# A change to a kernel

A Trainium2 kernel in raw Bass. Each change is traced through the code before it is run; then its result is given, and at the end why.

## The inputs

The reference program's inputs, by name, type and shape:

~~~text
x: float32 [16, 256, 2048]
ctx_1024: float32 [16, 256, 512]
g_xattn: float32 [1]
g_ffn: float32 [1]
L0_xattn_Wq: float32 [256, 256]
L0_xattn_Wk: float32 [256, 256]
L0_xattn_Wv: float32 [256, 256]
L0_xattn_Wskip: float32 [256, 256]
L0_ffn_lora_A: float32 [8, 16, 2048]
L0_ffn_lora_B: float32 [8, 2048, 16]
L0_ffn_W: float32 [2048, 2048]
L0_ffn_bias: float32 [2048]
L0_ffn_lora_weights: float32 [8]
~~~

## The kernel

This version passes the check below. Parts that the changes do not touch are left out, as marked.

~~~python
from contextlib import ExitStack
import concourse.bass as bass
from concourse import mybir
F32 = mybir.dt.float32
F16 = mybir.dt.float16
U32 = mybir.dt.uint32
ALU = mybir.AluOpType
ACT = mybir.ActivationFunctionType
AX = mybir.AxisListType
RMAX = bass.bass_isa.ReduceOp.max
P = 128
EXPONENT = 0x7F800000
TINY = 1e-30
EPS = 1e-5
U_EXP = 10
P_EXP = 14
IN_EXP = 6
GV_EXP = -7
W_EXP = 14
LORA_SCALE = 2.0
def flamingo_kernel(nc, x, ctx_in, g_xattn, g_ffn, wq, wk, wv, wskip, lora_a, lora_b, w, bias,
                    lora_weights, out):
    B, C, N = x.shape
    M = ctx_in.shape[2]
    NADAPT, RANK, D = lora_a.shape
    O = w.shape[0]
    CT = C // P
    MT = M // P
    CH = 512
    NQ = N // CH
    TPC = CH // P
    TPB = N // P
    KT = D // P
    OC = O // CH
    ST = B * C // P
    XPB = CT * NQ
    assert CT == 2 and MT == 4 and NQ == 4 and TPC == 4 and NADAPT * RANK == P
    x1_dram = nc.dram_tensor("x1_scratch", [B, C, N], F32, kind="Internal").ap()
# ... lines 39 to 43 left out
    with ExitStack() as outer:
        def sem(name):
            return outer.enter_context(nc.semaphore(name))
        def keep(name, shape, dt):
            return outer.enter_context(nc.sbuf_tensor(name, shape, dt))
        ident = keep("ident", [P, P], F32)
        xring = keep("xring", [P, 4, D], F32)
        u2 = keep("u2", [P, D], F32)
        bt = keep("bt", [P, O], F32)
        biasg = keep("biasg", [P, O], F32)
        tg = keep("tg", [P, 2], F32)
# ... lines 55 to 68 left out
        s_wstage = [sem(f"s_wstage{i}") for i in range(5)]
        def stage_of(blk):
            return blk % 4 if blk < 12 else (0, 1, 4, 0)[blk - 12]
        def load_w_block(eng, blk):
            oc, db = blk // 4, blk % 4
            src = w[oc * CH:(oc + 1) * CH, db * 512:(db + 1) * 512].rearrange("(t p) d -> p t d", p=P)
            eng.dma_start(w_stage[stage_of(blk)], src).then_inc(s_wstage[stage_of(blk)], 16)
        with ExitStack() as phase:
            def sb(name, shape, dt):
                return phase.enter_context(nc.sbuf_tensor(name, shape, dt))
            def ps(name):
                return phase.enter_context(nc.psum_tensor(name, [P, CH], F32))
# ... lines 81 to 137 left out
            s_tanh = sem("s_tanh")
            s_half = sem("s_half")
            s_biasg = sem("s_biasg")
            s_bias_in = sem("s_bias_in")
# ... lines 142 to 186 left out
            SCANS = O * D // (P * 1024)
            SPB = SCANS // B
            assert SPB == 2
            w_pieces = w.rearrange("o (h d) -> (o h) d", d=1024).rearrange("(n p) d -> n p d", p=P)
            LAG = 7
            def piece(b, par, s, first):
                if first and s < LAG:
                    return None
                q, rest = divmod(s - LAG if s >= LAG else s - LAG + TPB, 2 * CT)
                return (b, par, q, rest // 2, rest % 2) if s >= LAG else (b - 1, 1 - par, q, rest // 2, rest % 2)
            GV = {9: 0, 10: 1, 11: 2, 12: 3}
            def batches(emit, eng):
                emit(0, 0, True, False)
                with eng.Fori(0, (B - 2) // 2) as i:
                    emit(2 * i + 1, 1, False, False)
                    emit(2 * i + 2, 0, False, False)
                emit(B - 1, (B - 1) % 2, False, True)
            with nc.Block() as block:
                @block.sync
                def _(sp):
                    def store_x1(b, par, q, ct, n):
                        sp.wait_ge(s_x1, n + 1)
                        sp.dma_start(x1_rows[b, :, ct, q * CH:(q + 1) * CH],
                                     xb[:, par, ct, q * CH:(q + 1) * CH]).then_inc(s_x1_stored[q], 16)
                    def load_x(b, par, q):
                        sp.dma_start(xb[:, par, :, q * CH:(q + 1) * CH], x_rows[b, :, :, q * CH:(q + 1) * CH]
                                     ).then_inc(s_x_in[par][q], 16)
                    for i, t in enumerate((wq, wk, wv, wskip)):
                        sp.dma_start(w_nat[:, i, :, :], t.rearrange("(t p) c -> p t c", p=P)
                                     ).then_inc(s_w_in[i // 2], 16)
                    sp.dma_start(ctxr[:, :, :], ctx_rows[0, :, :, :]).then_inc(s_ctx_in, 16)
                    sp.dma_start(gates[:, 0:1], g_xattn.rearrange("(a n) -> a n", a=1).to_broadcast([P, 1])
                                 ).then_inc(s_gates_in, 16)
                    sp.dma_start(gates[:, 1:2], g_ffn.rearrange("(a n) -> a n", a=1).to_broadcast([P, 1])
                                 ).then_inc(s_gates_in, 16)
                    for q in range(NQ):
                        load_x(0, 0, q)
                    sp.dma_start(biasg[:, :], bias.rearrange("(a n) -> a n", a=1).to_broadcast([P, O])
                                 ).then_inc(s_bias_in, 16)
                    def load_ffn_weights():
                        sp.dma_start(a_nat, lora_a.rearrange("n r d -> (n r) d")).then_inc(s_lora_in, 16)
                        for n in range(NADAPT):
                            sp.dma_start(coef[n * RANK:(n + 1) * RANK, :],
                                         lora_weights[n:n + 1].rearrange("(a n) -> a n", a=1).to_broadcast([RANK, 1])
                                         ).then_inc(s_lora_in, 16)
                        load_w_block(sp, 0)
                        load_w_block(sp, 1)
                        load_w_block(sp, 2)
                        for n in range(NADAPT):
                            sp.dma_start(b_nat[:, :, n, :], lora_b[n].rearrange("(p t) r -> p t r", p=P)
                                         ).then_inc(s_lora_in, 16)
                    def emit(b, par, first, last):
                        if not last:
                            sp.wait_ge(s_ctxl, b + 1)
                            sp.dma_start(ctxr[:, :, :], ctx_rows[b + 1, :, :, :]).then_inc(s_ctx_in, 16)
                        for q in range(NQ):
                            if not first and q >= 2:
                                for ct in range(CT):
                                    store_x1(b - 1, 1 - par, q, ct, XPB * (b - 1) + CT * q + ct)
                            if not last:
                                if not first:
                                    sp.wait_ge(s_x1_stored[q], 16 * CT * b)
                                load_x(b + 1, 1 - par, q)
                        if first:
                            load_ffn_weights()
                        for q in range(2):
                            for ct in range(CT):
                                store_x1(b, par, q, ct, XPB * b + CT * q + ct)
                    batches(emit, sp)
                    for q in (2, 3):
                        for ct in range(CT):
                            store_x1(B - 1, (B - 1) % 2, q, ct, XPB * (B - 1) + CT * q + ct)
                    for q in range(NQ):
                        sp.wait_ge(s_x1_stored[q], 16 * CT * B)
                @block.gpsimd
                def _(pool):
                    nc.gpsimd.memset(ident[:, :], 0.0).then_inc(s_ident0, 1)
                    nc.gpsimd.memset(minus_half[:, :], -0.5).then_inc(s_half, 1)
                    pool.wait_ge(s_ident0, 1)
                    nc.gpsimd.affine_select(out=ident[:, :], in_=ident[:, :], compare_op=ALU.not_equal, fill=1.0,
                                            base=0, pattern=[[-1, P]], channel_multiplier=1).then_inc(s_ident, 1)
                    def rstd_of(b, par):
                        pool.wait_ge(s_vare, b + 1)
                        nc.gpsimd.tensor_tensor(rstd[:, par, :], vare[:, :], minus_half[:, 0:CT],
                                                ALU.pow).then_inc(s_rstd, 1)
                    def u_low(b, q):
                        for ct in range(CT):
                            pool.wait_ge(s_uh, 8 * b + 2 * q + ct + 1)
                            cols = slice(q * CH, (q + 1) * CH)
                            nc.gpsimd.tensor_tensor(ul[:, ct, cols], u32[:, ct, :], uh[:, ct, cols],
                                                    ALU.subtract).then_inc(s_ul, 1)
                    def ctx_max(b):
                        pool.wait_ge(s_cmax, b + 1)
                        nc.gpsimd.tensor_tensor(idle_pool[:, :], minus_half[:, 0:1], minus_half[:, 1:2], ALU.add)
                        nc.gpsimd.partition_all_reduce(cmaxa[:, :], cmax[:, :], P, RMAX).then_inc(s_cmaxa, 1)
                    pool.wait_ge(s_half, 1)
                    ctx_max(0)
                    pool.wait_ge(s_wmax, 3)
                    nc.gpsimd.partition_all_reduce(wmaxa[:, :], wmax[:, :], P, RMAX).then_inc(s_wmaxa, 1)
                    rstd_of(0, 0)
                    u_low(0, 0)
                    u_low(0, 1)
                    pool.wait_ge(s_bias_in, 16)
                    pool.wait_ge(s_tanh, 1)
                    nc.gpsimd.tensor_scalar(biasg[:, :], biasg[:, :], tg[:, 1:2], None, ALU.mult).then_inc(s_biasg, 1)
                    def emit(b, par, first, last):
                        if not last:
                            ctx_max(b + 1)
                        u_low(b, 2)
                        u_low(b, 3)
                        if not last:
                            rstd_of(b + 1, 1 - par)
                            u_low(b + 1, 0)
                            u_low(b + 1, 1)
                    batches(emit, pool)
                    pool.wait_ge(s_fmax, 3)
                    nc.gpsimd.partition_all_reduce(fmaxa[:, :], fmax[:, :], P, RMAX).then_inc(s_fmaxa, 1)
                @block.scalar
                def _(act):
                    act.wait_ge(s_gates_in, 32)
                    nc.scalar.activation(tg[:, :], gates[:, :], ACT.Tanh).then_inc(s_tanh, 1)
                    def ctx_high(b):
                        act.wait_ge(s_csc, 4 * b + 4)
                        nc.scalar.activation(ctxh[:, :, :], ctxr[:, :, :], ACT.Copy,
                                             scale=cscale[:, 0:1]).then_inc(s_ctxh, 1)
                    def gv_high(b, par, k):
                        act.wait_ge(s_gv_ps, 4 * b + k + 1)
                        dst = gh[:, par, k, :] if k < 2 else \
                            vh[:, par, 2 * k - 4:2 * k - 2, :].rearrange("p t c -> p (t c)")
                        nc.scalar.activation(dst, ps_gv[k][:, :], ACT.Copy, scale=2.0 ** GV_EXP).then_inc(s_gvh, 1)
                    def u_high(b, q, free):
                        if free is not None:
                            act.wait_ge(s_skip, free)
                        for ct in range(CT):
                            act.wait_ge(s_u32, 8 * b + 2 * q + ct + 1)
                            nc.scalar.activation(uh[:, ct, q * CH:(q + 1) * CH], u32[:, ct, :],
                                                 ACT.Copy).then_inc(s_uh, 1)
# ... lines 324 to 333 left out
                    def exp_tile(b, par, s, first):
                        j = TPB * b + s
                        act.wait_ge(s_nbias, j + 1)
                        if not (first and s < 4):
                            act.wait_ge(s_t, j - 3)
                        nc.scalar.activation(pf[:, s % 4, :], ps_e[s % 2][:, :], ACT.Exp,
                                             bias=nbias[:, s % 4:s % 4 + 1], scale=e_scale[:, par:par + 1],
                                             accum_out=rsum[:, s % 4:s % 4 + 1]).then_inc(s_exp, 1)
                    def p_high(j, s):
                        act.wait_ge(s_t, j + 1)
                        nc.scalar.activation(pth[:, (s // TPC) % 2, :, (s % TPC) * P:(s % TPC + 1) * P],
                                             ps_t[s % 2][:, :].rearrange("p (t n) -> p t n", t=MT),
                                             ACT.Copy, scale=2.0 ** P_EXP).then_inc(s_pth, 1)
                    def p_normalise(j, s):
                        act.wait_ge(s_rinv, j + 1)
                        nc.scalar.activation(pf[:, s % 4, :], pf[:, s % 4, :], ACT.Copy,
                                             scale=rinv[:, s % 4:s % 4 + 1]).then_inc(s_pn, 1)
                    def load_piece(n, i):
                        act.dma_start(wscan[:, i, :], w_pieces[n, :, :]).then_inc(s_scan_in[i], 16)
                    def scan(b, i, final):
                        n = SPB * b + i
                        if not final:
                            if not (isinstance(n, int) and n == 0):
                                act.wait_ge(s_scanned, n)
                            load_piece(n + 1, 1 - i)
                        act.wait_ge(s_scan_in[i], 16 * (b + 1))
                        nc.scalar.activation(wjunk[:, :], wscan[:, i, :], ACT.Abs,
                                             accum_out=wabs[:, bass.ds(n, 1)]).then_inc(s_scanned, 1)
                    load_piece(0, 0)
                    def emit(b, par, first, last):
                        for s in range(TPB):
                            if not last and s - 1 in GV:
                                gv_high(b + 1, 1 - par, GV[s - 1])
                            exp_tile(b, par, s, first)
                            if not (first and s < 1):
                                p_normalise(TPB * b + s - 1, (s - 1) % TPB)
                            if not (first and s < 2):
                                p_high(TPB * b + s - 2, (s - 2) % TPB)
                            if s == 2:
                                u_high(b, 2, None if first else XPB * b - 2)
                            if s == 6:
                                u_high(b, 3, None if first else XPB * b)
                            if not last and s == 5:
                                ctx_high(b + 1)
                            if not last and s == 13:
                                u_high(b + 1, 0, XPB * b + 2)
                            if not last and s == 14:
                                u_high(b + 1, 1, XPB * b + 4)
                            if s in (4, 11):
                                scan(b, 0 if s == 4 else 1, last and s == 11)
# ... lines 384 to 388 left out
                def _(dve):
                    def stats_of(b, par, q, ct):
                        if ct == 0:
                            dve.wait_ge(s_x_in[par][q], 8 * (b - par) + 16)
                        nc.vector.bn_stats(stats[:, ct, q, :], xb[:, par, ct, q * CH:(q + 1) * CH]
                                           ).then_inc(s_stats, 1)
                    def aggregate(b, par):
                        dve.wait_ge(s_stats, 8 * (b + 1))
                        nc.vector.tensor_copy(idle_dve[:, :], minus_half[:, 0:1])
                        for ct in range(CT):
                            nc.vector.bn_aggr(mv[:, ct, :], stats[:, ct, :, :].rearrange("p q s -> p (q s)")
                                              ).then_inc(s_aggr, 1)
                        dve.wait_ge(s_aggr, 2 * (b + 1))
                        nc.vector.tensor_copy(mean[:, par, :], mv[:, :, 0]).then_inc(s_mean, 1)
                        nc.vector.tensor_scalar(vare[:, :], mv[:, :, 1], EPS, 2.0 ** (-2 * U_EXP),
                                                ALU.add, ALU.mult).then_inc(s_vare, 1)
                    def normalise(b, par, q):
                        if q == 0:
                            dve.wait_ge(s_rstd, b + 1)
                            dve.wait_ge(s_mean, b + 1)
                        for ct in range(CT):
                            n = 8 * b + 2 * q + ct
                            if not (isinstance(n, int) and n < 2):
                                dve.wait_ge(s_ul, n - 1)
                            nc.vector.tensor_scalar(u32[:, ct, :], xb[:, par, ct, q * CH:(q + 1) * CH],
                                                    mean[:, par, ct:ct + 1], rstd[:, par, ct:ct + 1],
                                                    ALU.subtract, ALU.mult).then_inc(s_u32, 1)
                    def ctx_absmax(b):
                        dve.wait_ge(s_ctx_in, 16 * (b + 1))
                        nc.vector.tensor_reduce(cmax[:, :], ctxr[:, :, :], AX.XY, ALU.max,
                                                apply_absolute_value=True).then_inc(s_cmax, 1)
                    def power_of_two(dst, rec, scale, src, exponent, sem_, base):
                        nc.vector.tensor_scalar(rec, src, TINY, None, ALU.max).then_inc(sem_, 1)
                        dve.wait_ge(sem_, base + 1)
                        nc.vector.tensor_scalar(dst.bitcast(U32), rec.bitcast(U32), EXPONENT, None,
                                                ALU.bitwise_and).then_inc(sem_, 1)
                        dve.wait_ge(sem_, base + 2)
                        nc.vector.reciprocal(rec, dst).then_inc(sem_, 1)
                        dve.wait_ge(sem_, base + 3)
                        nc.vector.tensor_scalar(scale, rec, 2.0 ** exponent, None, ALU.mult).then_inc(sem_, 1)
                    def ctx_scale(b, par):
                        dve.wait_ge(s_cmaxa, b + 1)
                        power_of_two(cpow[:, :], crec[:, :], cscale[:, :], cmaxa[:, :], IN_EXP, s_csc, 4 * b)
                        nc.vector.tensor_tensor(e_scale[:, par:par + 1], cpow[:, :], c_exp[:, :], ALU.mult
                                                ).then_inc(s_escale, 1)
                    def attention_scale(b, par):
                        dve.wait_ge(s_csc, 4 * b + 2)
                        nc.vector.tensor_tensor(a_att[:, par:par + 1], cpow[:, :], c_att[:, :], ALU.mult
                                                ).then_inc(s_a_att, 1)
                    def ctx_low(b):
                        dve.wait_ge(s_ctxh, b + 1)
                        dve.wait_ge(s_csc, 4 * b + 4)
                        nc.vector.scalar_tensor_tensor(
                            out=ctxl[:, :, :].rearrange("p t m -> p (t m)"), in0=ctxr[:, :, :].rearrange("p t m -> p (t m)"),
                            scalar=cscale[:, 0:1], in1=ctxh[:, :, :].rearrange("p t m -> p (t m)"),
                            op0=ALU.mult, op1=ALU.subtract).then_inc(s_ctxl, 1)
                    def gv_low(b, par, k):
                        dve.wait_ge(s_gvh, 4 * b + k + 1)
                        dst, hi = (gl[:, par, k, :], gh[:, par, k, :]) if k < 2 else \
                            (vl[:, par, 2 * k - 4:2 * k - 2, :].rearrange("p t c -> p (t c)"),
                             vh[:, par, 2 * k - 4:2 * k - 2, :].rearrange("p t c -> p (t c)"))
                        nc.vector.scalar_tensor_tensor(out=dst, in0=ps_gv[k][:, :], scalar=2.0 ** GV_EXP, in1=hi,
                                                       op0=ALU.mult, op1=ALU.subtract).then_inc(s_gv, 1)
                    def row_max(b, par, s):
                        j = TPB * b + s
                        dve.wait_ge(s_energy, j + 1)
                        nc.vector.tensor_reduce(nmax[:, s % 4:s % 4 + 1], ps_e[s % 2][:, :], AX.X, ALU.max,
                                                negate=True).then_inc(s_nmax, 1)
                        if s == 0:
                            dve.wait_ge(s_escale, b + 1)
                        dve.wait_ge(s_nmax, j + 1)
                        nc.vector.tensor_tensor(nbias[:, s % 4:s % 4 + 1], nmax[:, s % 4:s % 4 + 1],
                                                e_scale[:, par:par + 1], ALU.mult).then_inc(s_nbias, 1)
                    def row_sum(j, s):
                        dve.wait_ge(s_exp, j + 1)
                        nc.vector.reciprocal(rinv[:, s % 4:s % 4 + 1], rsum[:, s % 4:s % 4 + 1]).then_inc(s_rinv, 1)
                    def p_low(j, s):
                        dve.wait_ge(s_pth, j + 1)
                        cols = slice((s % TPC) * P, (s % TPC + 1) * P)
                        nc.vector.scalar_tensor_tensor(out=ptl[:, (s // TPC) % 2, :, cols],
                                                       in0=ps_t[s % 2][:, :].rearrange("p (t n) -> p t n", t=MT),
                                                       scalar=2.0 ** P_EXP, in1=pth[:, (s // TPC) % 2, :, cols],
                                                       op0=ALU.mult, op1=ALU.subtract).then_inc(s_ptl, 1)
                    def add_piece(what):
                        b, par, q, ct, is_att = what
                        x1 = xb[:, par, ct, q * CH:(q + 1) * CH]
                        n = XPB * b + CT * q + ct
                        if not is_att:
                            dve.wait_ge(s_skip, n + 1)
                            nc.vector.scalar_tensor_tensor(out=x1, in0=ps_s[ct][:, :], scalar=a_skip[:, 0:1],
                                                           in1=x1, op0=ALU.mult, op1=ALU.add).then_inc(s_skip_add, 1)
                        else:
                            dve.wait_ge(s_att, n + 1)
# ... lines 482 to 484 left out
                            nc.vector.scalar_tensor_tensor(out=x1, in0=ps_a[ct][:, :], scalar=a_att[:, par:par + 1],
                                                           in1=x1, op0=ALU.mult, op1=ALU.add).then_inc(s_x1, 1)
                    dve.wait_ge(s_half, 1)
                    ctx_absmax(0)
# ... lines 489 to 500 left out
                    for i in range(3):
                        dve.wait_ge(s_wth, i + 1)
                        nc.vector.scalar_tensor_tensor(
                            out=wtl[:, i, :, :].rearrange("p t c -> p (t c)"),
                            in0=ps_wt[i][:, :], scalar=wscale[:, i:i + 1],
                            in1=wth[:, i, :, :].rearrange("p t c -> p (t c)"),
                            op0=ALU.mult, op1=ALU.subtract).then_inc(s_wtl, 1)
                    for q in range(1, NQ):
                        for ct in range(CT):
# ... lines 510 to 527 left out
                    def emit(b, par, first, last):
                        for s in range(TPB):
                            j = TPB * b + s
                            if s - 1 in GV:
                                if last:
                                    bt_quarter(GV[s - 1])
                                else:
                                    gv_low(b + 1, 1 - par, GV[s - 1])
                            row_max(b, par, s)
                            if not (first and s < 1):
                                row_sum(j - 1, (s - 1) % TPB)
                            if not (first and s < 3):
                                p_low(j - 3, (s - 3) % TPB)
                            if s > 0 and piece(b, par, s - 1, first):
                                add_piece(piece(b, par, s - 1, first))
                            elif s == 0 and not first:
                                add_piece(piece(b - 1, 1 - par, TPB - 1, False))
                            if s == 2:
                                normalise(b, par, 2)
                            if s == 6:
                                normalise(b, par, 3)
                            if not last:
                                if s == 2:
                                    ctx_absmax(b + 1)
                                if s == 4:
                                    ctx_scale(b + 1, 1 - par)
                                if s == 5:
                                    ctx_low(b + 1)
                                if s == LAG + 1:
                                    attention_scale(b + 1, 1 - par)
                                if s in STATS:
                                    stats_of(b + 1, 1 - par, STATS[s], 0)
                                    stats_of(b + 1, 1 - par, STATS[s], 1)
                                if s == 12:
                                    aggregate(b + 1, 1 - par)
                                if s == 13:
                                    normalise(b + 1, 1 - par, 0)
                                if s == 14:
                                    normalise(b + 1, 1 - par, 1)
                            elif s == 5:
                                dve.wait_ge(s_lora_in, 16 * (1 + 2 * NADAPT))
                                max_of_lora(0, a_nat)
                            elif s == 14:
                                dve.wait_ge(s_gv, 4 * B + 4)
                                max_of_lora(1, bt[:, :])
                            elif s == 15:
                                dve.wait_ge(s_scanned, SCANS)
                                nc.vector.tensor_reduce(fmax[:, 2:3], wabs[:, :], AX.X, ALU.max).then_inc(s_fmax, 1)
                    def bt_quarter(k):
                        dve.wait_ge(s_gv_ps, 4 * B + k + 1)
                        nc.vector.tensor_scalar(
                            bt[:, :].rearrange("q (p t) -> q t p", t=KT)[:, 4 * k:4 * k + 4, :],
                            ps_gv[k][:, :].rearrange("q (t p) -> q t p", t=4), coef[:, 0:1], LORA_SCALE,
                            ALU.mult, ALU.mult).then_inc(s_gv, 1)
                    def max_of_lora(i, t):
                        nc.vector.tensor_reduce(fmax[:, i:i + 1], t, AX.X, ALU.max,
                                                apply_absolute_value=True).then_inc(s_fmax, 1)
                    def ffn_scale():
                        dve.wait_ge(s_fmaxa, 1)
                        nc.vector.tensor_tensor(fbound[:, 0:1], fmaxa[:, 0:1], fmaxa[:, 1:2], ALU.mult).then_inc(s_fsc, 1)
                        dve.wait_ge(s_fsc, 1)
                        nc.vector.scalar_tensor_tensor(out=fbound[:, 1:2], in0=fbound[:, 0:1], scalar=float(P),
                                                       in1=fmaxa[:, 2:3], op0=ALU.mult, op1=ALU.add).then_inc(s_fsc, 1)
                        dve.wait_ge(s_fsc, 2)
                        power_of_two(fpow[:, :], frec[:, :], fscale[:, :], fbound[:, 1:2], W_EXP, s_fsc, 2)
                        nc.vector.tensor_scalar(a_ffn[:, :], fpow[:, :], tg[:, 1:2], 2.0 ** (-U_EXP - W_EXP),
                                                ALU.mult, ALU.mult).then_inc(s_fsc, 1)
                    STATS = {3: 0, 6: 1, 9: 2, 11: 3}
                    batches(emit, dve)
# ... lines 597 to 605 left out
                def _(pe):
                    def split_product(dst, terms, finish):
                        ops = [(lo_l if k == 2 else hi_l, lo_r if k == 1 else hi_r)
                               for (hi_l, lo_l), (hi_r, lo_r) in terms for k in range(3)]
                        for n, (lhs, rhs) in enumerate(ops):
                            ins = nc.tensor.matmul(dst, lhs, rhs, start=n == 0, stop=n == len(ops) - 1)
                        if finish is not None:
                            ins.then_inc(finish, 1)
# ... lines 614 to 646 left out
                    def energy(b, par, s, first):
                        j = TPB * b + s
                        if s % TPC == 0:
                            pe.wait_ge(s_ul, 8 * b + 2 * (s // TPC) + 2)
                        if s == 0:
                            pe.wait_ge(s_gv, 4 * b + 2)
                        if not (first and s < 2):
                            pe.wait_ge(s_exp, j - 1)
                        split_product(ps_e[s % 2][:, :],
                                      [((uh[:, k, s * P:(s + 1) * P], ul[:, k, s * P:(s + 1) * P]),
                                        (gh[:, par, k, :], gl[:, par, k, :])) for k in range(CT)], s_energy)
                    def transpose_p(j, s):
                        pe.wait_ge(s_pn, j + 1)
                        if not (isinstance(j, int) and j < 2):
                            pe.wait_ge(s_ptl, j - 1)
                        for mt in range(MT):
                            ins = nc.tensor.transpose(ps_t[s % 2][:, mt * P:(mt + 1) * P],
                                                      pf[:, s % 4, mt * P:(mt + 1) * P], ident[:, :])
                        ins.then_inc(s_t, 1)
                    def transpose_lora_b(k):
                        if k == 0:
                            pe.wait_ge(s_lora_in, 16 * (1 + 2 * NADAPT))
                        for t in range(4):
                            ins = nc.tensor.transpose(ps_gv[k][:, t * P:(t + 1) * P],
                                                      b_nat[:, 4 * k + t, :, :].rearrange("p n r -> p (n r)"),
                                                      ident[:, :])
                        ins.then_inc(s_gv_ps, 1)
                    def sum_piece(what, first):
# ... lines 675 to 683 left out
                        else:
                            pe.wait_ge(s_x1 if is_att else s_skip_add, n - 1)
                        if not is_att:
                            split_product(ps_s[ct][:, :],
# ... lines 688 to 694 left out
                        split_product(ps_a[ct][:, :],
                                      [((vh[:, par, m, rows], vl[:, par, m, rows]),
                                        (pth[:, q % 2, m, :], ptl[:, q % 2, m, :])) for m in range(MT)], s_att)
                    def emit(b, par, first, last):
                        for s in range(TPB):
                            energy(b, par, s, first)
                            if s in GV:
                                k = GV[s]
                                pe.wait_ge(s_x1 if k % 2 else s_skip_add, XPB * b + k // 2 + 1)
                                if last:
                                    transpose_lora_b(k)
                                else:
                                    g_or_v(b + 1, 1 - par, k)
                            if piece(b, par, s, first):
                                sum_piece(piece(b, par, s, first), first)
                            if not (first and s < 2):
                                transpose_p(TPB * b + s - 2, (s - 2) % TPB)
# ... lines 712 to 716 left out
        with ExitStack() as phase:
            def sb(name, shape, dt):
                return phase.enter_context(nc.sbuf_tensor(name, shape, dt))
            def ps(name):
                return phase.enter_context(nc.psum_tensor(name, [P, CH], F32))
# ... lines 722 to 728 left out
            GROUPS = P // 32
            ps_w = [ps(f"ps_w{i}") for i in range(4)]
            ps_f = [ps(f"ps_f{i}") for i in range(OC)]
            w_stage.append(u2t[:, 1, :, :, :].rearrange("p h t n -> p (h t n)").bitcast(F32)
                           .rearrange("p (t d) -> p t d", t=4))
            def turned(r):
                return u2t[:, r % 2, :, :, :].rearrange("p h t n -> p (h t n)").bitcast(F32)
            s_unit = sem("s_unit")
# ... lines 737 to 744 left out
            s_u2 = sem("s_u2")
            s_xbias = sem("s_xbias")
            s_turned = sem("s_turned")
            s_spread = sem("s_spread")
            s_u2h = sem("s_u2h")
            s_u2l = sem("s_u2l")
            s_f = sem("s_f")
            s_out = sem("s_out")
            def rows_part(k):
                return u2[:, :].rearrange("p (j t n) -> p t j n", j=GROUPS, t=KT)[:, 4 * k:4 * k + 4, :, :]
            def split_part(r, lo, k):
                return u2t[:, r % 2, lo, 4 * k:4 * k + 4, :].rearrange("p t (j n) -> p t j n", j=GROUPS)
            ROWS_AT = {10: 0, 11: 1, 12: 2, 13: 3}
            def row_tiles(emit, eng):
                for r in range(4):
                    emit(r, 0, r, r == 0, False)
                with eng.Fori(1, ST // 4 - 1) as i:
                    for r in range(4):
                        emit(4 * i + r, i, r, False, False)
                for r in range(4):
                    emit(ST - 4 + r, ST // 4 - 1, r, False, r == 3)
            with nc.Block() as block:
                @block.sync
                def _(sp):
                    def load_row(i, r):
                        sp.dma_start(xring[:, r, :], x1_tiles[i, :, :]).then_inc(s_row_in[r], 16)
                    def spread(i, r):
                        sp.wait_ge(s_turned, i + 1)
                        for j in range(GROUPS):
                            for g in range(GROUPS):
                                sp.dma_start(u2[g * 32:(g + 1) * 32, j * CH:(j + 1) * CH],
                                             turned(r)[j * 32:(j + 1) * 32, g * CH:(g + 1) * CH]
                                             ).then_inc(s_spread, 16)
                    load_w_block(sp, 3)
                    load_w_block(sp, 14)
                    for blk in range(4, 14):
                        sp.wait_ge(s_unit, 4 * (blk - 3))
                        load_w_block(sp, blk)
                    sp.wait_ge(s_unit, 4 * 11)
                    load_row(0, 0)
                    sp.wait_ge(s_unit, 4 * 13)
                    load_w_block(sp, 15)
                    spread(0, 0)
                    sp.wait_ge(s_unit, OC * KT)
                    load_row(1, 1)
                    load_row(2, 2)
                    def emit(i, f, r, first, last):
                        if not (isinstance(i, int) and i + 3 >= ST):
                            if not first:
                                sp.wait_ge(s_out_stored, 16 * i)
                            load_row(i + 3, (r + 3) % 4)
                        if not last:
                            spread(i + 1, r + 1)
                        if last:
                            for oc in range(OC):
                                sp.wait_ge(s_out, OC * i + oc + 1)
                                sp.dma_start(out_tiles[i, :, oc * CH:(oc + 1) * CH],
                                             xring[:, r, oc * CH:(oc + 1) * CH]).then_inc(s_out_stored, 16)
                        else:
                            sp.wait_ge(s_out, OC * (i + 1))
                            sp.dma_start(out_tiles[i, :, :], xring[:, r, :]).then_inc(s_out_stored, 16)
                    row_tiles(emit, sp)
                    sp.wait_ge(s_out_stored, 16 * (ST - 1 + OC))
                @block.gpsimd
                def _(pool):
                    def prepare(i, r):
                        pool.wait_ge(s_vare2, i + 1)
                        nc.gpsimd.tensor_tensor(rstd2[:, :], vare2[:, :], minus_half[:, 0:1],
                                                ALU.pow).then_inc(s_rstd2, 1)
                        pool.wait_ge(s_u2, i + 1)
                        nc.gpsimd.tensor_tensor(xring[:, r, :], xring[:, r, :], biasg[:, :],
                                                ALU.add).then_inc(s_xbias, 1)
                    def emit(i, f, r, first, last):
                        if not last:
                            prepare(i + 1, (r + 1) % 4)
                    prepare(0, 0)
                    row_tiles(emit, pool)
                @block.scalar
                def _(act):
                    def w_high(oc, kt):
                        act.wait_ge(s_unit, KT * oc + kt + 1)
                        nc.scalar.activation(wh[:, bass.ds(KT * oc + kt, 1), :], ps_w[kt % 4][:, None, :],
                                             ACT.Copy, scale=fscale[:, 0:1]).then_inc(s_wh, 1)
                    def u2_high(i, r, ks):
                        for k in ks:
                            if k == 0:
                                act.wait_ge(s_spread, 16 * GROUPS * GROUPS * (i + 1))
                            nc.scalar.activation(split_part(r, 0, k), rows_part(k), ACT.Copy).then_inc(s_u2h, 1)
                    def emit(i, f, r, first, last):
                        if not last:
                            u2_high(i + 1, r + 1, range(4))
                    with act.Fori(0, OC - 1) as oc:
                        for kt in range(KT):
                            w_high(oc, kt)
                    for kt in range(KT):
                        w_high(OC - 1, kt)
                        if kt in ROWS_AT:
                            u2_high(0, 0, [ROWS_AT[kt]])
                    row_tiles(emit, act)
                @block.vector
                def _(dve):
                    def row_stats(i, f, r, qs):
                        if qs[0] == 0:
                            dve.wait_ge(s_row_in[r], 16 * (f + 1))
                        for q in qs:
                            nc.vector.bn_stats(stats2[:, q, :], xring[:, r, q * CH:(q + 1) * CH]).then_inc(s_stats2, 1)
                    def row_aggregate(i):
                        dve.wait_ge(s_stats2, 4 * (i + 1))
                        nc.vector.tensor_copy(idle_dve[:, :], minus_half[:, 0:1])
                        nc.vector.bn_aggr(mv2[:, :], stats2[:, :, :].rearrange("p q s -> p (q s)")).then_inc(s_aggr2, 1)
                        dve.wait_ge(s_aggr2, i + 1)
                        nc.vector.tensor_scalar(vare2[:, :], mv2[:, 1:2], EPS, 2.0 ** (-2 * U_EXP),
                                                ALU.add, ALU.mult).then_inc(s_vare2, 1)
                    def row_normalise(i, r):
                        dve.wait_ge(s_rstd2, i + 1)
                        if isinstance(i, int) and i == 0:
                            dve.wait_ge(s_unit, KT * (OC - 1))
                        else:
                            dve.wait_ge(s_u2l, 4 * i)
                        nc.vector.tensor_scalar(
                            u2[:, :].rearrange("p (g t a) -> p t g a", g=GROUPS, t=KT),
                            xring[:, r, :].rearrange("p (t g a) -> p t g a", g=GROUPS, t=KT),
                            mv2[:, 0:1], rstd2[:, 0:1], ALU.subtract, ALU.mult).then_inc(s_u2, 1)
                        dve.wait_ge(s_u2, i + 1)
                        if not (isinstance(i, int) and i < 2):
                            dve.wait_ge(s_f, OC * (i - 1))
                        nc.vector.transpose(turned(r), u2[:, :]).then_inc(s_turned, 1)
                    def u2_low(i, r, ks):
                        for k in ks:
                            dve.wait_ge(s_u2h, 4 * i + k + 1)
                            nc.vector.tensor_tensor(split_part(r, 1, k), rows_part(k), split_part(r, 0, k),
                                                    ALU.subtract).then_inc(s_u2l, 1)
                    def finish(i, r, oc):
                        dve.wait_ge(s_f, OC * i + oc + 1)
                        if oc == 0:
                            dve.wait_ge(s_xbias, i + 1)
                        o = xring[:, r, oc * CH:(oc + 1) * CH]
                        nc.vector.scalar_tensor_tensor(out=o, in0=ps_f[oc][:, :], scalar=a_ffn[:, 0:1], in1=o,
                                                       op0=ALU.mult, op1=ALU.add).then_inc(s_out, 1)
                    def w_low(oc, kt):
                        dve.wait_ge(s_wh, KT * oc + kt + 1)
                        n = bass.ds(KT * oc + kt, 1)
                        nc.vector.scalar_tensor_tensor(
                            out=wl[:, n, :], in0=ps_w[kt % 4][:, None, :], scalar=fscale[:, 0:1],
                            in1=wh[:, n, :], op0=ALU.mult, op1=ALU.subtract).then_inc(s_wl, 1)
                    with dve.Fori(0, OC - 1) as oc:
                        for kt in range(KT):
                            w_low(oc, kt)
                    for kt in range(KT):
                        w_low(OC - 1, kt)
                        if kt < 2:
                            row_stats(0, 0, 0, (2 * kt, 2 * kt + 1))
                        if kt == 2:
                            row_aggregate(0)
                        if kt == 3:
                            row_normalise(0, 0)
                        if kt in ROWS_AT:
                            u2_low(0, 0, [ROWS_AT[kt]])
                    def emit(i, f, r, first, last):
                        if not last:
                            row_stats(i + 1, f + (1 if r == 3 else 0), (r + 1) % 4, range(4))
                            row_aggregate(i + 1)
                            row_normalise(i + 1, (r + 1) % 4)
                        finish(i, r, 0)
                        if not last:
                            u2_low(i + 1, r + 1, (0, 1))
                        finish(i, r, 1)
                        if not last:
                            u2_low(i + 1, r + 1, (2, 3))
                        finish(i, r, 2)
                        finish(i, r, 3)
                    row_tiles(emit, dve)
                @block.tensor
                def _(pe):
                    def unit(oc, kt):
                        stage = stage_of(4 * (OC - 1) + kt // 4) if isinstance(oc, int) and oc == OC - 1 else kt // 4
                        if kt % 4 == 0:
                            if isinstance(oc, int) and oc == OC - 1:
                                pe.wait_ge(s_wstage[stage], 16 * {12: 4, 13: 4, 14: 1, 15: 5}[12 + kt // 4])
                            else:
                                pe.wait_ge(s_wstage[stage], 16 * (oc + 1))
                        if not (isinstance(oc, int) and oc == 0 and kt < 4):
                            pe.wait_ge(s_wl, KT * oc + kt - 3)
                        for t in range(4):
                            nc.tensor.matmul(ps_w[kt % 4][:, t * P:(t + 1) * P],
                                             w_stage[stage][:, t, (kt % 4) * P:(kt % 4 + 1) * P],
                                             ident[:, :], is_transpose=True, start=t == 0, stop=False)
                        nc.tensor.matmul(ps_w[kt % 4][:, :], a_nat[:, kt * P:(kt + 1) * P],
                                         bt[:, bass.ds(CH * oc, CH)], start=False, stop=True).then_inc(s_unit, 1)
                    for kt in range(KT):
                        unit(0, kt)
                    with pe.Fori(1, OC - 1) as oc:
                        for kt in range(KT):
                            unit(oc, kt)
                    def product(i, r, oc):
                        if oc == 0:
                            pe.wait_ge(s_u2l, 4 * (i + 1))
                        if isinstance(i, int) and i == 0:
                            pe.wait_ge(s_wl, KT * (oc + 1))
                        if not (isinstance(i, int) and i == 0):
                            pe.wait_ge(s_out, OC * (i - 1) + oc + 1)
                        for kt in range(KT):
                            hi, lo = u2t[:, r % 2, 0, kt, :], u2t[:, r % 2, 1, kt, :]
                            n = oc * KT + kt
                            nc.tensor.matmul(ps_f[oc][:, :], hi, wh[:, n, :], start=kt == 0, stop=False)
                            nc.tensor.matmul(ps_f[oc][:, :], hi, wl[:, n, :], start=False, stop=False)
                            ins = nc.tensor.matmul(ps_f[oc][:, :], lo, wh[:, n, :], start=False,
                                                   stop=kt == KT - 1)
                        ins.then_inc(s_f, 1)
                    for kt in range(KT):
                        unit(OC - 1, kt)
                    def emit(i, f, r, first, last):
                        for oc in range(OC):
                            product(i, r, oc)
                    row_tiles(emit, pe)
_INS = ["x", "ctx_1024", "g_xattn", "g_ffn", "L0_xattn_Wq", "L0_xattn_Wk", "L0_xattn_Wv", "L0_xattn_Wskip",
        "L0_ffn_lora_A", "L0_ffn_lora_B", "L0_ffn_W", "L0_ffn_bias", "L0_ffn_lora_weights"]
def kernel(**inputs):
# ... lines 963 to 968 left out
    for name in _INS:
        a = _np.ascontiguousarray(inputs[name])
        arrays[f"in_{name}"] = a
        args.append(nc.dram_tensor(f"in_{name}", a.shape, _mybir.dt.from_np(a.dtype), kind="ExternalInput").ap())
    args.append(nc.dram_tensor("out_0", inputs["x"].shape, _mybir.dt.float32, kind="ExternalOutput").ap())
# ... lines 974 to 977 left out
~~~

## The check

Each version is built for the chip and then run in the instruction-level simulator with its race detector on. The run must end, and the outputs must be finite and agree with the reference within bounds. A version can fail by a data race, a semaphore race, a deadlock, NaN or inf, wrong values, a read of memory that it has not written, or a refusal by the build. The simulator fills memory that was never written with NaN and refuses most reads of bytes that still belong to an earlier tile.

## Change 1, to the kernel above

~~~diff
--- before.py
+++ after.py
@@ -221,22 +221,23 @@
                                  ).then_inc(s_gates_in, 16)
                     for q in range(NQ):
                         load_x(0, 0, q)
-                    sp.dma_start(biasg[:, :], bias.rearrange("(a n) -> a n", a=1).to_broadcast([P, O])
-                                 ).then_inc(s_bias_in, 16)
                     def load_ffn_weights():
                         sp.dma_start(a_nat, lora_a.rearrange("n r d -> (n r) d")).then_inc(s_lora_in, 16)
                         for n in range(NADAPT):
                             sp.dma_start(coef[n * RANK:(n + 1) * RANK, :],
                                          lora_weights[n:n + 1].rearrange("(a n) -> a n", a=1).to_broadcast([RANK, 1])
                                          ).then_inc(s_lora_in, 16)
-                        load_w_block(sp, 0)
-                        load_w_block(sp, 1)
-                        load_w_block(sp, 2)
                         for n in range(NADAPT):
                             sp.dma_start(b_nat[:, :, n, :], lora_b[n].rearrange("(p t) r -> p t r", p=P)
                                          ).then_inc(s_lora_in, 16)
+                        for blk in range(3):
+                            load_w_block(sp, blk)
+                        sp.dma_start(biasg[:, :], bias.rearrange("(a n) -> a n", a=1).to_broadcast([P, O])
+                                     ).then_inc(s_bias_in, 16)
                     def emit(b, par, first, last):
-                        if not last:
+                        if last:
+                            load_ffn_weights()
+                        else:
                             sp.wait_ge(s_ctxl, b + 1)
                             sp.dma_start(ctxr[:, :, :], ctx_rows[b + 1, :, :, :]).then_inc(s_ctx_in, 16)
                         for q in range(NQ):
@@ -247,8 +248,6 @@
                                 if not first:
                                     sp.wait_ge(s_x1_stored[q], 16 * CT * b)
                                 load_x(b + 1, 1 - par, q)
-                        if first:
-                            load_ffn_weights()
                         for q in range(2):
                             for ct in range(CT):
                                 store_x1(b, par, q, ct, XPB * b + CT * q + ct)
@@ -286,9 +285,6 @@
                     rstd_of(0, 0)
                     u_low(0, 0)
                     u_low(0, 1)
-                    pool.wait_ge(s_bias_in, 16)
-                    pool.wait_ge(s_tanh, 1)
-                    nc.gpsimd.tensor_scalar(biasg[:, :], biasg[:, :], tg[:, 1:2], None, ALU.mult).then_inc(s_biasg, 1)
                     def emit(b, par, first, last):
                         if not last:
                             ctx_max(b + 1)
@@ -299,6 +295,9 @@
                             u_low(b + 1, 0)
                             u_low(b + 1, 1)
                     batches(emit, pool)
+                    pool.wait_ge(s_bias_in, 16)
+                    pool.wait_ge(s_tanh, 1)
+                    nc.gpsimd.tensor_scalar(biasg[:, :], biasg[:, :], tg[:, 1:2], None, ALU.mult).then_inc(s_biasg, 1)
                     pool.wait_ge(s_fmax, 3)
                     nc.gpsimd.partition_all_reduce(fmaxa[:, :], fmax[:, :], P, RMAX).then_inc(s_fmaxa, 1)
                 @block.scalar
@@ -754,7 +753,7 @@
                 return u2[:, :].rearrange("p (j t n) -> p t j n", j=GROUPS, t=KT)[:, 4 * k:4 * k + 4, :, :]
             def split_part(r, lo, k):
                 return u2t[:, r % 2, lo, 4 * k:4 * k + 4, :].rearrange("p t (j n) -> p t j n", j=GROUPS)
-            ROWS_AT = {10: 0, 11: 1, 12: 2, 13: 3}
+            ROWS_AT = {13: (0,), 14: (1,), 15: (2, 3)}
             def row_tiles(emit, eng):
                 for r in range(4):
                     emit(r, 0, r, r == 0, False)
@@ -769,9 +768,11 @@
                     def load_row(i, r):
                         sp.dma_start(xring[:, r, :], x1_tiles[i, :, :]).then_inc(s_row_in[r], 16)
                     def spread(i, r):
-                        sp.wait_ge(s_turned, i + 1)
-                        for j in range(GROUPS):
-                            for g in range(GROUPS):
+                        early = [(0, 0), (0, 1), (1, 0), (1, 1)]
+                        for half in range(2):
+                            sp.wait_ge(s_turned, 2 * i + half + 1)
+                            for j, g in [(j, g) for j in range(GROUPS) for g in range(GROUPS)
+                                         if ((j, g) in early) == (half == 0)]:
                                 sp.dma_start(u2[g * 32:(g + 1) * 32, j * CH:(j + 1) * CH],
                                              turned(r)[j * 32:(j + 1) * 32, g * CH:(g + 1) * CH]
                                              ).then_inc(s_spread, 16)
@@ -839,7 +840,7 @@
                     for kt in range(KT):
                         w_high(OC - 1, kt)
                         if kt in ROWS_AT:
-                            u2_high(0, 0, [ROWS_AT[kt]])
+                            u2_high(0, 0, ROWS_AT[kt])
                     row_tiles(emit, act)
                 @block.vector
                 def _(dve):
@@ -865,10 +866,14 @@
                             u2[:, :].rearrange("p (g t a) -> p t g a", g=GROUPS, t=KT),
                             xring[:, r, :].rearrange("p (t g a) -> p t g a", g=GROUPS, t=KT),
                             mv2[:, 0:1], rstd2[:, 0:1], ALU.subtract, ALU.mult).then_inc(s_u2, 1)
-                        dve.wait_ge(s_u2, i + 1)
-                        if not (isinstance(i, int) and i < 2):
+                    def row_turn(i, r, halves):
+                        if halves[0] == 0:
+                            dve.wait_ge(s_u2, i + 1)
+                        if halves[0] == 0 and not (isinstance(i, int) and i < 2):
                             dve.wait_ge(s_f, OC * (i - 1))
-                        nc.vector.transpose(turned(r), u2[:, :]).then_inc(s_turned, 1)
+                        for h in halves:
+                            half = slice(h * D // 2, (h + 1) * D // 2)
+                            nc.vector.transpose(turned(r)[:, half], u2[:, half]).then_inc(s_turned, 1)
                     def u2_low(i, r, ks):
                         for k in ks:
                             dve.wait_ge(s_u2h, 4 * i + k + 1)
@@ -894,17 +899,20 @@
                         w_low(OC - 1, kt)
                         if kt < 2:
                             row_stats(0, 0, 0, (2 * kt, 2 * kt + 1))
+                        if kt == 1:
+                            row_aggregate(0)
                         if kt == 2:
-                            row_aggregate(0)
-                        if kt == 3:
                             row_normalise(0, 0)
+                        if kt in (3, 5):
+                            row_turn(0, 0, (kt // 2 - 1,))
                         if kt in ROWS_AT:
-                            u2_low(0, 0, [ROWS_AT[kt]])
+                            u2_low(0, 0, ROWS_AT[kt])
                     def emit(i, f, r, first, last):
                         if not last:
                             row_stats(i + 1, f + (1 if r == 3 else 0), (r + 1) % 4, range(4))
                             row_aggregate(i + 1)
                             row_normalise(i + 1, (r + 1) % 4)
+                            row_turn(i + 1, r + 1, (0, 1))
                         finish(i, r, 0)
                         if not last:
                             u2_low(i + 1, r + 1, (0, 1))
~~~

### Trace

1. The hunks, in order.
 - SP phase 1: the `biasg` load, the three `load_w_block` calls and the LoRA loads move. All go into `load_ffn_weights()`, now called first thing in `emit` when `last`. Semaphores `s_bias_in`, `s_lora_in`, `s_wstage[0..2]`.
 - Pool phase 1: the `biasg` multiply moves from before `batches` to after it, with its waits on `s_bias_in` and `s_tanh`.
 - `ROWS_AT` becomes `{13: (0,), 14: (1,), 15: (2, 3)}`.
 - SP `spread`: 16 DMAs in two groups, with `s_turned` targets `2*i+half+1`.
 - ACT and DVE: `u2_high` and `u2_low` take the tuples of `ROWS_AT`.
 - DVE: the transpose becomes `row_turn`, in two column halves of `u2` and `turned(r)`.
 - DVE prologue: aggregate at kt 1, normalise at kt 2, halves at kt 3 and 5. `emit` calls `row_turn(i + 1, r + 1, (0, 1))`.

2. Sizes. `KT` is D/128, and the index `ROWS_AT` keys and `4*k:4*k+4` with k up to 3 give KT = 16, D = 2048. `GROUPS` is 4, `CH` 512, and `s_unit` reaches OC*KT = 64 with OC = 4. `turned(r)` is 2*16*128 fp16, which is 8192 bytes, or 2048 fp32 columns.

3. Do the late LoRA loads reach their readers? Readers printed: DVE at last s==5 waits `s_lora_in` at 16*(1+2*NADAPT); PE `transpose_lora_b(0)` waits the same total. The loads number 1 + NADAPT + NADAPT, so the total is exact and no partial count is awaited. `bt_quarter` reads `coef` after `s_gv_ps` from those transposes. SP issues them at the start of the last emit with no wait of its own beyond those of batch B-2, none of which depends on LoRA data. No cycle. The targets `a_nat`, `coef`, `b_nat` and the stages were filled during the first batch before, so nothing printed uses them in another role between that batch and the last one. DVE's left-out prologue lines are not visible here.

4. Weight blocks 0, 1 and 2 increment `s_wstage[0..2]` once each before phase 2 starts. PE's `unit(0, 0)` waits `s_wstage[0]` at 16, and stages 1 and 2 likewise. Block 4 into stage 0 is issued only after `s_unit` 4, which already implies the 16. Two DMAs in flight on one of these semaphores cannot arise. Order preserved by `sp.wait_ge(s_unit, 4 * (blk - 3))`.

5. Bias path. DMA writes `biasg`, then `pool.wait_ge(s_bias_in, 16)`, `pool.wait_ge(s_tanh, 1)`, multiply, `s_biasg`. Could Pool block here while somebody needs it? All `ctx_max`, `rstd_of` and `u_low` calls have been issued by then; what remains is `fmaxa`, needed by `ffn_scale` only. SP issues the bias before any `store_x1` wait of the last batch, so the wait resolves. Does a waiter on `s_biasg` sit in an early place? None is printed; the waiter, if there is one, lies in left-out lines. A wait at the end of the phase would still be met.

6. Reader of `biasg` in phase 2: Pool `prepare(0, 0)`. It follows `nc.Block()` end and waits on `s_vare2` and `s_u2`. `partition_all_reduce` stands between the multiply and `prepare(0, 0)` and touches only `fmax` and `fmaxa`. Harmless.

7. Removed from Pool's start: the `s_tanh` wait. Did other engines inherit order on `tg` through Pool? `a_ffn` reads `tg` at the end of phase 1 in `ffn_scale`, after `s_fmaxa` ≥ 1, and Pool reaches that increment only after the moved `s_tanh` wait. The computation of `c_att` is in left-out lines and is not guessed.

8. `spread`, memory. Half 0 of the transpose reads `u2[:, 0:1024]` and writes `turned[:, 0:1024]`. VectorE transposes independent 32x32 blocks, so cutting at column 1024 alters no block. Early pairs (j, g) in {0,1}x{0,1} read `turned` columns g*512.. below 1024, written by half 0. They write `u2` columns j*512.. below 1024, read by half 0 only. Half 1, possibly in flight, reads `u2[:, 1024:2048]` and writes `turned[:, 1024:2048]`: disjoint on both sides. The remaining 12 pairs wait for count 2*i+2. A late pair such as (2, 0) reads early `turned` columns but writes `u2` column 1024, which half 1 has read by then. Pair (0, 2) reads `turned` column 1024, also ready. If early had contained (0,2) this would race; it does not.

9. `s_turned` values: row 0 gives 1, 2; row 5 gives 11, 12 and the waits are 2*5+1 = 11 and 12; row ST-1 gives 2*ST. Each half increments once on one FIFO engine, so the counts fit. `s_spread` still gets 4+12 = 16 DMAs of 16, 256 per row, matched by `16 * GROUPS * GROUPS * (i + 1)`. Only the full count of a row is awaited, and the next row's DMAs cannot start before `row_normalise` saw `s_u2l` 4*i, later than the previous wait. No borrowed increments.

10. `row_turn` waits. Prologue: kt 3 gives 3//2-1 = 0, kt 5 gives 1. Half 0 waits `s_u2` 1; half 1 comes later on the same queue after that wait, so `u2` is visible. For row 1, (0, 1): one wait, two transposes. Row 2 waits `s_f` 4*(2-1) = 4, product of row 0 done, before rewriting slot 0. In `emit` r+1 may be 4, and `turned` takes 4 % 2 = 0, parity of i+1. Correct.

11. Overwrite of `turned` by `u2_high`: it writes `u2t` slot r%2 after all 256 of the row's spread count. All reads are finished.

12. Prologue order. kt 0: bn_stats 0, 1; kt 1: 2, 3, then aggregate waits `s_stats2` 4. kt 2: normalise waits `s_rstd2` 1 (Pool needs only `s_vare2` 1) and `s_unit` 48. The w_low(3, 2) just before already needed unit 51. So overwriting `u2`, even if it is stage 3 (block 11, units up to 48), is safe.

13. Deadlock in the last weight group? SP: row 0 load at unit 44, block 15 at unit 52, then spread waits `s_turned` 1 and 2. Unit 52 needs `s_wl` 48 only. DVE reaches kt 5 after unit 54, which needs `s_wl` 50; its blocks 12 and 13 were loaded on units 36 and 40. DVE's kt 2 stop depends on the row 0 load, issued after unit 44. Then ACT at kt 13 waits spread 256, after w_high(3, 13); DVE w_low(3, 13) passes and waits `s_u2h` 1. ACT kt 14 needs unit 63, which needs `s_wl` 59, already met. kt 15: unit 64 needs 60 by `KT * oc + kt - 3`. `u2_low` with (2, 3) follows `u2_high` 3 and 4. No ring closes.

14. Slot 1 of `u2t` is also stage 4 (block 14, units 57..60). `row_turn(1, 1, ...)` comes after w_low(3, 15), hence after unit 64. Both halves are covered.

15. New operands: fp32 [128, 1024] SBUF transpose, contiguous, dimensions multiples of 32, both operands starting at partition 0. No new tensor, so no space question.

16. Weighing. No printed fault. The riskiest new access is the early spread writing `u2[:, 0:1024]` while half 1 may run; `((j, g) in early) == (half == 0)` with the column split closes it. What remains open are unseen waiters on `s_biasg` and unseen early readers of LoRA data. A pass is expected; a deadlock would be the likeliest failure if one existed.

Verdict before the run: it passes the check (chance of passing: 88 in 100).

### Result

The version passed the check.

## Why change 1 passed

A near version failed with a data race:

~~~text
RaceCondition: Single-core race (core 0)
WRITE(u2) without proper synchronization with prior op READ(u2) which is DVE instruction #1899, but this WRITE is only synchronized with DVE instructions through #1896. The current op is SDMA packets on HWDGE queue of SP (qSPDynamicHW) engines 0,1,2,3,4,5,6,7,8,9,10,11,12,13,14,15 (#251 on engine 0).
Prior Instruction I-5310 : DVE StreamTranspose out=[dt.float32@u2t_set+1024:[[4096, 128], [1, 1024]]] in=[dt.float32@u2_set+1024:[[2048, 128], [1, 1024]]]  update:S[s_turned]++1
[cut]
~~~

From that version to this one (the hunks that bear on the fault; 5 others are left out):

~~~diff
--- before.py
+++ after.py
@@ -770,8 +769,9 @@
                         sp.dma_start(xring[:, r, :], x1_tiles[i, :, :]).then_inc(s_row_in[r], 16)
                     def spread(i, r):
-                        for g in range(GROUPS):
-                            if g % 2 == 0:
-                                sp.wait_ge(s_turned, 2 * i + g // 2 + 1)
-                            for j in range(GROUPS):
+                        early = [(0, 0), (0, 1), (1, 0), (1, 1)]
+                        for half in range(2):
+                            sp.wait_ge(s_turned, 2 * i + half + 1)
+                            for j, g in [(j, g) for j in range(GROUPS) for g in range(GROUPS)
+                                         if ((j, g) in early) == (half == 0)]:
                                 sp.dma_start(u2[g * 32:(g + 1) * 32, j * CH:(j + 1) * CH],
                                              turned(r)[j * 32:(j + 1) * 32, g * CH:(g + 1) * CH]
~~~

The code's access ranges decide this. Each spread DMA writes `u2` columns from `j * CH` and reads `turned(r)` columns from `g * CH`. It may start only when the transpose half that reads those `u2` columns and the half that wrote those `turned` columns are both counted. With `CH` 512 and halves of 1024 columns, only j and g both in {0, 1} may go after the first count. That is exactly `early = [(0, 0), (0, 1), (1, 0), (1, 1)]`, selected by `if ((j, g) in early) == (half == 0)` behind `sp.wait_ge(s_turned, 2 * i + half + 1)`.

The near version chose by g alone: `sp.wait_ge(s_turned, 2 * i + g // 2 + 1)` stood before `for j in range(GROUPS)`. Its reads of `turned` were covered, but for g 0 and 1 the pairs with j 2 and 3 wrote `u2` columns 1024 to 2047 after only the first half was counted. The message names this conflict: a WRITE(u2) on the SP queue against the read by I-5310, a StreamTranspose with input `u2_set+1024`, DVE instruction #1899, while the write was ordered only through #1896. The exact (j, g) of the DMA is not printed; likely it is (2, 0), the first such pair in issue order. The new filter sends all j 2 and 3 pairs after the second count.

The trace in hindsight. The forecast was right. Step 8 decided it: it checked both the `turned` ranges read and the `u2` ranges written, and noted that pair (2, 0) overwrites columns that half 1 must have read first. That is the near version's fault. Step 9's counts hold: 4 + 12 DMAs of 16 give 256 per row, and the last row's target is 2*ST. Step 13's unit 54 needing `s_wl` 50, and step 14's units 57 to 60, also recount. 

Steps 3, 5 and 7 left open unseen early readers of the LoRA data, waiters on `s_biasg` and the computation of `c_att`. Step 12 treated `u2` as stage 3 only conditionally. The pass settles these doubts for the simulator; chip behaviour was not run.

To carry over. When an in-place exchange between two buffers is split so that DMAs start after part of a transpose, check for each DMA both the half that produced what it reads and the half that still reads what it overwrites; its wait must cover the later of the two.
